# A change to a kernel

A Trainium2 kernel in raw Bass for eight cores. Each change is traced through the code before it is run; then its result is given, and at the end why.

## The inputs

From the reference program:

~~~python
kernel_name = 'mk_sandwich_d1_jaxref_1024_da24b4'
~~~

The reference program's inputs, by name, type and shape, before any split over the cores:

~~~text
L0_attn_input_sequence: float32 [16, 4096, 1024]
L0_attn_steps_raw: float32 [256]
L0_attn_G_raw: float32 [256]
L0_attn_A_raw: float32 [256]
L0_attn_B_mat: float32 [256, 1024, 2]
L0_attn_C_mat: float32 [1024, 256, 2]
L0_attn_D_vec: float32 [1024]
L0_ffn_w1: float32 [4096, 1024]
L0_ffn_b1: float32 [4096]
L0_ffn_w2: float32 [1024, 4096]
L0_ffn_b2: float32 [1024]
~~~

## The kernel

This version passes the check below. Parts that the changes do not touch are left out, as marked.

~~~python
import numpy as np
from contextlib import ExitStack
import concourse.bass as bass
import concourse.mybir as mybir
from concourse.bass_utils import run_bass_kernel_spmd
F32 = mybir.dt.float32
BF16 = mybir.dt.bfloat16
FP16 = mybir.dt.float16
FP8 = mybir.dt.float8e4
AF = mybir.ActivationFunctionType
ALU = mybir.AluOpType
H = 1024
P = 256
HF = 4096
T = 512
# ... lines 16 to 18 left out
FIRST = 2
# ... lines 20 to 25 left out
    def did(self, *name):
        self.n += 1
        if name:
            self.at[name] = self.n
        return self.n
# ... lines 31 to 34 left out
class Dry:
    def op(self, *args, **kwargs):
        return self
    wait_ge = then_inc = copy = matmul = transpose = activation = dma_start = op
    tensor_copy = tensor_tensor = tensor_scalar = tensor_relu = reciprocal = memset = op
    tensor_tensor_scan = scalar_tensor_tensor = bn_stats = bn_aggr = tensor_reduce = op
def build_program(nc: bass.Bass, L=4096, SEQS=2):
    NCH = L // T
    NU = NCH * SEQS
# ... lines 44 to 49 left out
    d_D = nc.dram_tensor("D_vec", [H], F32, kind="ExternalInput").ap()
    d_w1 = nc.dram_tensor("w1", [HF, H], F32, kind="ExternalInput").ap()
    d_b1 = nc.dram_tensor("b1", [HF], F32, kind="ExternalInput").ap()
    d_w2 = nc.dram_tensor("w2", [H, HF], F32, kind="ExternalInput").ap()
    d_b2 = nc.dram_tensor("b2", [H], F32, kind="ExternalInput").ap()
    d_id = nc.dram_tensor("ident", [128, 128], F32, kind="ExternalInput").ap()
    d_out = nc.dram_tensor("out", [SEQS, L, H], F32, kind="ExternalOutput").ap()
# ... lines 57 to 59 left out
    with es:
        def sb(name, shape, dt):
            return es.enter_context(nc.sbuf_tensor(name, shape, dt))
        cB = sb("cB", [128, 8 * 512], BF16)
        cC = sb("cC", [128, 4 * H], BF16)
        gab = sb("gab", [128, 4 * T], F32)
        gG = sb("gG", [128, 4 * T], F32)
        drep = sb("drep", [128, H], BF16)
        b2rep = sb("b2rep", [128, H], F32)
        a2rep = sb("a2rep", [128, H], F32)
        b1col = sb("b1col", [128, 32], F32)
        a1col = sb("a1col", [128, 32], F32)
        w1r = [sb(f"w1r{r}", [128, 8 * 512], FP8) for r in range(3)]
        w2r = sb("w2r", [128, 32 * H], FP8)
        gel = sb("gel", [128, 32 * T], FP16)
        XS = sb("xs", [128, NSLOT * H], F32)
        id16 = XS.ap().bitcast(BF16)[:, 14 * H:14 * H + 128]
        id32 = XS[:, 7 * H + 64:7 * H + 192]
        pv = XS[:, 7 * H + 192:7 * H + 240]
        a2acc = XS[:, 7 * H + 240:7 * H + 272]
        a2col = XS[:, 7 * H + 272:7 * H + 280]
        xl = [sb(f"xl{r}", [128, H], F32) for r in range(2)]
        pool = [sb(f"pool{r}", [128, H], F32) for r in range(3)]
        n1tm = sb("n1tm", [128, 4 * H], BF16)
        n1fm = sb("n1fm", [128, 8 * T], BF16)
        n2fm = sb("n2fm", [128, 8 * T], BF16)
        n2tm = [sb(f"n2tm{r}", [128, H], BF16) for r in range(2)]
        U = sb("u", [128, 4 * T], F32)
        ys = sb("ys", [128, 4 * T], BF16)
        raw = sb("raw", [128, 4 * 12], F32)
        mv = sb("mv", [128, 16 * 2], F32)
        te = sb("te", [128, 16], F32)
        rsn = sb("rsn", [128, 16 * 2], F32)
        mhalf = sb("mhalf", [128, 2], F32)
        half = sb("half", [128, 2], F32)
        wst = [sb(f"wst{r}", [128, H], F32) for r in range(3)]
        cAT = sb("cAT", [128, 4], F32)
        cST = sb("cST", [128, 4], F32)
        cBT = sb("cBT", [128, 4], F32)
        dlc = [sb(f"dlc{s}", [128, 4], F32) for s in range(SEQS)]
        dls = [sb(f"dls{s}", [128, 4], F32) for s in range(SEQS)]
        pce = sb("pce", [128, 4], F32)
        pse = sb("pse", [128, 4], F32)
        tt1 = sb("tt1", [128, 4], F32)
        tt2 = sb("tt2", [128, 4], F32)
        tt3 = sb("tt3", [128, 4], F32)
        tt4 = sb("tt4", [128, 4], F32)
        pb = [es.enter_context(nc.psum_tensor(f"pb{r}", [128, 512], F32)) for r in range(2)]
        pcm = [es.enter_context(nc.psum_tensor(f"pc{r}", [128, 1024], F32)) for r in range(2)]
        ptf = [es.enter_context(nc.psum_tensor(f"pt{r}", [128, 512], F32)) for r in range(2)]
        pt = [p.ap().bitcast(BF16) for p in ptf]
        def sem(name):
            return es.enter_context(nc.semaphore(name))
        pe_done = sem("pe_done")
        dve_done = sem("dve_done")
        act_done = sem("act_done")
        gp_done = sem("gp_done")
        d_par = sem("d_par")
        d_BC = [sem("d_B"), sem("d_C")]
        d_wst = [sem(f"d_wst{r}") for r in range(12)]
        d_w1w = [sem(f"d_w1w{r}") for r in range(3)]
        d_w1s = [sem(f"d_w1r{r}") for r in range(3)]
        d_xl = [sem(f"d_xl{r}") for r in range(2)]
        d_xs = [sem(f"d_xs{r}") for r in range(NSLOT)]
        d_st = [sem(f"d_st{r}") for r in range(NSLOT)]
# ... lines 125 to 132 stand in the diff
        slots8 = XS.ap().bitcast(FP8)
        BANK = {}
        def stage(j):
            if j < 32:
                return stageF[:, (j % 8) * H:(j % 8 + 1) * H]
# ... lines 138 to 140 left out
        def turned(p):
            return slots8[:, (4 + p % 3) * 4 * H:(5 + p % 3) * 4 * H]
        def by_dve(j):
            return j >= 32 and j % 2 == 0
        def slot(u, m):
            k = (4 * u + m) % NSLOT
            return XS[:, k * H:(k + 1) * H]
# ... lines 148 to 177 left out
        def sp_program(e):
# ... lines 179 to 210 left out
            def load_w1(n):
                if n >= 8 * min(FIRST + 1, NU):
                    return
                if n >= 3:
                    e.wait_ge(pe_done, E_["f1", (n - 3) // 8, ((n - 3) % 8) * 4 + 3])
# ... lines 216 to 221 left out
            def load_cw(u, p):
                if u > FIRST or p >= 5:
                    e.wait_ge(pe_done, E_["f1", u, 4 * p + 3])
                elif p >= 3:
                    e.wait_ge(pe_done, E_["f2", u - 1, 3])
                if u == FIRST and p == 0:
                    for r in range(3):
                        e.wait_ge(d_cw[r], 16 * len(range(r, 8, 3)))
                e.dma_start(out=RING[p], in_=s_cw[p, :, :].rearrange("q (k j) -> q k j", k=8)).then_inc(d_rg[p], 16)
            def load_rw(u, p):
# ... lines 232 to 249 stand in the diff
            e.dma_start(out=pool[0][4:6, 0:128], in_=d_A.rearrange("(h p) -> h p", p=128)).then_inc(d_par, 16)
            e.dma_start(out=pool[0][32:64, 0:128], in_=d_b1.rearrange("(a p) -> a p", p=128)).then_inc(d_par, 16)
            e.dma_start(out=pool[2][0:1, :], in_=d_D[None, :]).then_inc(d_par, 16)
            e.dma_start(out=XS[0:1, 6 * H:7 * H], in_=d_b2[None, :]).then_inc(d_par, 16)
# ... lines 254 to 271 left out
            for j in range(32, 64):
# ... lines 273 to 277 left out
                if j in (36, 39, 44, 49, 54, 59):
                    load_w1((36, 39, 44, 49, 54, 59).index(j) + 3)
                if j == 35 and NU > 1:
# ... lines 281 to 288 stand in the diff
                load_w1(n)
            if NU > 2:
                load_xl(2, 0)
# ... lines 292 to 311 stand in the diff
                if NU > 2:
                    load_xs(2, 0)
# ... lines 314 to 328 left out
                    load_xl(3, 2)
                    load_xl(3, 3)
# ... lines 331 to 353 stand in the diff
                v, w = u + 1, u + 2
                if u == FIRST:
# ... lines 356 to 376 left out
                if u == FIRST:
# ... lines 378 to 384 left out
                if u == FIRST:
# ... lines 386 to 392 left out
                if w < NU:
                    load_xl(w, 2)
# ... lines 395 to 412 stand in the diff
                load_rw(v, 0)
                load_rw(v, 1)
# ... lines 415 to 566 left out
        def pe_program(e):
            used = []
            wn = [0]
            def bank(*name):
# ... lines 571 to 580 stand in the diff
            def eight(srcs, *name):
                b = bank(*name)
                for k in range(8):
                    tr = e.transpose(pt[b][:, k * 128:(k + 1) * 128], srcs[k], id16)
                tr.then_inc(pe_done, 1)
                E_.did(*name)
            def four(srcs, *name):
                b = bank(*name)
                for k in range(4):
                    tr = e.transpose(ptf[b][:, k * 128:(k + 1) * 128], srcs[k], id32[:, :])
                tr.then_inc(pe_done, 1)
# ... lines 592 to 599 left out
            def t1(v, i):
                e.wait_ge(act_done, A_["ap", 1, v, i])
                eight([n1tm[:, i * H + k * 128:i * H + (k + 1) * 128] for k in range(8)], "t1", v, i)
# ... lines 603 to 613 stand in the diff
                    e.wait_ge(dve_done, V_["mix", 0, b + 2])
                elif v >= 2:
# ... lines 616 to 618 left out
                for k in range(8):
                    mm = e.matmul(bps(v, b), cB[:, k * 512 + b * 128:k * 512 + (b + 1) * 128],
                                  n1fm[:, k * T:(k + 1) * T], start=(k == 0), stop=(k == 7))
                mm.then_inc(pe_done, 1)
                E_.did("bu", v, b)
            def c_tile(v, m):
# ... lines 625 to 628 left out
                elif v >= FIRST + 2:
# ... lines 630 to 636 left out
                for kb in range(4):
                    for ng in range(2):
                        mm = e.matmul(pcm[m % 2][:, ng * 512:(ng + 1) * 512],
                                      ys[:, kb * T + m * 128:kb * T + (m + 1) * 128],
                                      cC[:, kb * H + ng * 512:kb * H + (ng + 1) * 512],
# ... lines 642 to 644 left out
            def ffn1(u, hb):
                g = 8 * u + hb // 4
                hbq = hb % 4
                if hbq == 0 and u > FIRST:
                    e.wait_ge(d_rg[hb // 4], 32 * (u - FIRST))
# ... lines 650 to 659 left out
                else:
                    e.wait_ge(dve_done, V_["a2rep"])
# ... lines 662 to 669 stand in the diff
                                  n2fm[:, k * T:(k + 1) * T], start=(k == 0), stop=(k == 7))
                mm.then_inc(pe_done, 1)
                E_.did("f1", u, hb)
            def ffn2(u, m, hb):
# ... lines 674 to 684 left out
                for ng in range(2):
                    mm = e.matmul(pcm[m % 2][:, ng * 512:(ng + 1) * 512],
                                  gel[:, hb * T + m * 128:hb * T + (m + 1) * 128],
                                  w2r[:, hb * H + ng * 512:hb * H + (ng + 1) * 512],
# ... lines 689 to 692 left out
            def product(u, t, name):
                X, Z, Y = pcm[t][:, 0:512], pcm[t][:, 512:1024], ptf[t][:, :]
                dst = {"p1": X, "p6": X, "p7": X, "p2": Z, "p4": Z, "p5": Y, "p3": Y}[name]
                half, m = {"p1": (0, t), "p2": (1, t), "p5": (0, t + 2), "p6": (0, t),
                           "p3": (1, t), "p7": (0, t + 2), "p4": (1, t + 2)}[name]
                if name == "p1":
# ... lines 699 to 701 left out
                    elif u > FIRST:
                        e.wait_ge(dve_done, V_["c21", u - 1, t])
                    else:
# ... lines 705 to 712 stand in the diff
                    e.wait_ge(act_done, A_["s5", u, t])
                elif name == "p7":
# ... lines 715 to 717 left out
                for k in range(16):
                    c = k // 8
                    if k % 8 == 0 and name in ("p5", "p6", "p3", "p7"):
                        e.wait_ge(dve_done, V_[{"p5": "S1", "p6": "S2", "p3": "S4", "p7": "S3"}[name], u, t, c])
                    if k % 8 == 0 and name in PIECE and t == 0:
                        e.wait_ge(d_rg[PIECE[name] + c], 16 * (2 * (u - FIRST) + 1))
                    if name in PIECE:
                        rhs = RING[PIECE[name] + c][:, k % 8, :]
                    else:
                        rhs = w2v[:, {"p1": 0, "p2": 16, "p3": 16}[name] + k, (512 if name == "p3" else 0):][:, 0:512]
                    blk = half * 16 + k
                    mm = e.matmul(dst, gel[:, blk * T + m * 128:blk * T + (m + 1) * 128], rhs,
                                  start=(k == 0 and name in ("p1", "p2", "p5", "p4")), stop=(k == 15),
# ... lines 731 to 736 left out
            e.transpose(pcm[0][:, 0:6], pool[0][0:6, 0:128], id32[0:6, 0:6]).then_inc(pe_done, 1)
            E_.did("ptr")
            e.transpose(pcm[1][:, 0:32], pool[0][32:64, 0:128], id32[32:64, 32:64]).then_inc(pe_done, 1)
# ... lines 740 to 769 left out
            for kphi in range(4):
                for h in range(2):
                    four([cview[:, 4 * h + db, (kphi % 2) * 128:(kphi % 2 + 1) * 128, kphi // 2] for db in range(4)],
                         "cC", kphi, h)
# ... lines 774 to 785 left out
            t3(0, 0)
            t3(0, 1)
            pump(NEARLY - 23)
            t3(0, 2)
            t3(0, 3)
            for hb in range(32):
# ... lines 792 to 797 stand in the diff
                        c_tile(1, (27, 28, 30, 31).index(hb))
            for m in range(4):
                for hb in range(32):
                    ffn2(0, m, hb)
                    if m == 0 and hb == 20:
# ... lines 803 to 805 left out
                            mm = e.matmul(pb[ng][:, :], wst[1][:, 0:128], wst[0][:, ng * 512:(ng + 1) * 512],
                                          start=True, stop=True)
# ... lines 808 to 817 stand in the diff
                    ffn1(u, hb)
                    if v < NU and u < FIRST and hb in (8, 10, 16, 18):
# ... lines 820 to 829 stand in the diff
                for t in range(2):
                    for name in PROD:
                        product(u, t, name)
# ... lines 833 to 838 stand in the diff
                for j in range(wn[0], min(64, wn[0] + n)):
                    for h in range(2):
# ... lines 841 to 847 left out
                        else:
                            db, q = (j - 32) // 4, j % 4
                            if j == 32 and h == 0:
                                e.wait_ge(pe_done, E_["cC", 3, 1])
# ... lines 852 to 854 left out
                        e.activation(dst, ptf[BANK.get(("w", j, h), 0)][:, :].rearrange("q (k j) -> q k j", k=4), AF.Sign,
# ... lines 856 to 859 left out
                    if j < 32:
                        e.activation(stage(j), stage(j), AF.Abs, scale=1.0 / H,
                                     accum_out=a1col[:, j:j + 1]).then_inc(act_done, 1)
                    else:
# ... lines 864 to 871 stand in the diff
            def b_out(k):
                e.wait_ge(pe_done, E_["cB", k])
                e.copy(cB.ap().rearrange("q (k j) -> q k j", k=8)[:, :, k * 128:(k + 1) * 128],
                       pt[BANK.get(("cB", k), 0)].rearrange("q (k j) -> q k j", k=8)).then_inc(act_done, 1)
                A_.did("evac", "cB", k)
            def c_out(k, h):
                e.wait_ge(pe_done, E_["cC", k, h])
                e.activation(cC[:, k * H + h * 512:k * H + (h + 1) * 512], ptf[BANK.get(("cC", k, h), 0)][:, :], AF.Identity,
                             scale=-1.0 if k >= 2 else 1.0).then_inc(act_done, 1)
                A_.did("evac", "cC", k, h)
            def b_scale(h):
                e.wait_ge(dve_done, V_["fscale"])
                e.wait_ge(d_BC[0], 32)
                e.activation(n2fm[:, h * 2048:(h + 1) * 2048], bcF[:, h * 2048:(h + 1) * 2048], AF.Identity,
# ... lines 886 to 893 left out
            def n1(v, i):
                if v >= 1:
# ... lines 896 to 909 stand in the diff
            def last(u, m):
                apply(4, u, m, pool[qix(u, m)][:, :], pool[qix(u, m)][:, :])
            def keep(u, t, what):
                src, m, ng = {"s1": (pcm[t][:, 0:512], t, 0), "s5": (ptf[t][:, :], t + 2, 1),
                              "s2": (pcm[t][:, 0:512], t, 1), "s3": (pcm[t][:, 0:512], t + 2, 0)}[what]
                e.wait_ge(pe_done, E_["f2", u, t, {"s1": "p1", "s5": "p5", "s2": "p6", "s3": "p7"}[what]])
                if what == "s1" and t == 0:
                    e.wait_ge(dve_done, V_["out", u - 1, 3 if u > FIRST else 2])
# ... lines 918 to 921 left out
                elif what in ("s1", "s5"):
                    e.wait_ge(dve_done, V_["out", u - 1, 3 if u == FIRST else 1 if what == "s1" else 2])
                e.copy(pool[qix(u, m)][:, ng * 512:(ng + 1) * 512], src).then_inc(act_done, 1)
                A_.did(what, u, t)
            def gelu(u, hb):
                e.wait_ge(pe_done, E_["f1", u, hb])
# ... lines 928 to 936 left out
            e.copy(drep[:, :], pcm[1][:, :]).then_inc(act_done, 1)
# ... lines 938 to 942 left out
            e.copy(b2rep[:, :], pcm[0][:, :]).then_inc(act_done, 1)
# ... lines 944 to 968 left out
            n2(0, 0)
            pump(1)
            mixed(0, 3)
            n2(0, 1)
            pump(NEARLY - 23)
            n2(0, 2)
            n2(0, 3)
            for hb in range(32):
# ... lines 977 to 979 left out
                if hb:
                    pump(2 if hb % 4 == 0 else 1)
# ... lines 982 to 987 stand in the diff
                        mixed(1, 1)
            if NU > 1:
# ... lines 990 to 994 left out
            if NU > 1:
                n2(1, 0)
                n2(1, 1)
# ... lines 998 to 1009 stand in the diff
                for hb in range(32):
                    gelu(u, hb)
                    if hb == 3:
                        last(u - 1, 3 if u <= FIRST else 1)
                    if hb == 6 and u > FIRST:
                        last(u - 1, 3)
                    mx, nx = ((13, 15, 22, 24), (17, 19, 28, 30)) if u < FIRST else ((15, 17, 22, 24), (18, 20, 26, 28))
                    if v < NU and hb in mx:
# ... lines 1018 to 1048 stand in the diff
            e.wait_ge(gp_done, G_["ln", 4, NU - 1, 3])
            for ng in (1, 0):
# ... lines 1051 to 1053 left out
        def dve_program(e):
            sn = [0]
            M, A, S = ALU.mult, ALU.add, ALU.subtract
            def after(mark):
                e.wait_ge(dve_done, mark)
            def tt(out, in0, in1, op, *name):
                if V_.n:
                    e.wait_ge(dve_done, V_.n)
                e.tensor_tensor(out, in0, in1, op).then_inc(dve_done, 1)
                return V_.did(*name)
# ... lines 1064 to 1068 left out
            def cp(out, in_, *name):
                if V_.n:
                    e.wait_ge(dve_done, V_.n)
                e.tensor_copy(out, in_).then_inc(dve_done, 1)
                return V_.did(*name)
# ... lines 1074 to 1084 left out
            def evac(dst, *name):
                e.wait_ge(pe_done, E_[name])
                e.tensor_copy(dst, pt[BANK.get(name, 0)].rearrange("q (k j) -> q k j", k=8)).then_inc(dve_done, 1)
# ... lines 1088 to 1117 left out
                    stats(1, v, i, xl[k % 2])
# ... lines 1119 to 1128 stand in the diff
                return U[:, (b % 2) * T:(b % 2 + 1) * T]
            def u2(b):
                return U[:, (2 + b % 2) * T:(3 + b % 2) * T]
            def umul(v, b):
                e.wait_ge(pe_done, E_["bu", v, b])
# ... lines 1134 to 1136 left out
                e.tensor_tensor(u1(b), bps(v, b), gab[:, hp * T:(hp + 1) * T], M).then_inc(dve_done, 1)
                V_.did("u1", v, b)
                e.tensor_tensor(u2(b), bps(v, b), gab[:, (2 + hp) * T:(3 + hp) * T], M).then_inc(dve_done, 1)
                V_.did("u", v, b)
            def tail(v, b):
                s, hp = v % SEQS, b % 2
                after(V_["u1", v, b])
                e.tensor_tensor_scan(u1(b), u1(b), u1(b), dlc[s][:, b:b + 1], A, ALU.bypass).then_inc(dve_done, 1)
                V_.did("sc1", v, b)
                after(V_["u", v, b])
                e.tensor_tensor_scan(u2(b), u2(b), u2(b), dls[s][:, b:b + 1], A, ALU.bypass).then_inc(dve_done, 1)
                V_.did("sc2", v, b)
                after(V_["sc1", v, b])
                e.tensor_copy(pce[:, b:b + 1], u1(b)[:, T - 1:T]).then_inc(dve_done, 1)
                V_.did("pce", v, b)
                after(V_["sc2", v, b])
                e.tensor_copy(pse[:, b:b + 1], u2(b)[:, T - 1:T]).then_inc(dve_done, 1)
                V_.did("pse", v, b)
                after(V_["pce", v, b])
                e.tensor_tensor(u1(b), u1(b), gG[:, hp * T:(hp + 1) * T], M).then_inc(dve_done, 1)
                V_.did()
                after(V_["pse", v, b])
                e.tensor_tensor(u2(b), u2(b), gG[:, (2 + hp) * T:(3 + hp) * T], M).then_inc(dve_done, 1)
                after(V_.did())
                if b == 0 and v >= 1:
                    e.wait_ge(pe_done, E_["c", v - 1, 3])
                e.tensor_tensor(ys[:, b * T:(b + 1) * T], u1(b), u2(b), A).then_inc(dve_done, 1)
                V_.did("ys", v, b)
            def carry(v):
                s = v % SEQS
                tt(tt1[:, :], cAT[:, :], pce[:, :], M)
                tt(tt2[:, :], cST[:, :], pse[:, :], M)
                tt(tt3[:, :], cAT[:, :], pse[:, :], M)
                tt(tt4[:, :], cBT[:, :], pce[:, :], M)
                tt(dlc[s][:, :], tt1[:, :], tt2[:, :], A)
                tt(dls[s][:, :], tt3[:, :], tt4[:, :], S)
            def mix(v, m):
                q = pool[pix(v, m)]
                e.wait_ge(pe_done, E_["c", v, m])
                after(V_["dt", v, m])
                if v == 1 and m == 3:
# ... lines 1178 to 1182 left out
                elif 2 <= v <= FIRST and m >= 2:
                    after(V_["x1", v, 0] if m == 2 else V_["x1", v - 1, 3])
                elif 2 <= v <= FIRST:
# ... lines 1186 to 1188 left out
                elif v == FIRST + 1:
                    after(V_["out", v - 2, 3])
                elif v > FIRST:
                    after(V_["out", v - 2, 2 - m])
                e.tensor_tensor(q[:, :], pcm[m % 2][:, :], n1tm[:, m * H:(m + 1) * H], A).then_inc(dve_done, 1)
                after(V_.did("mix", v, m))
                stats(3, v, m, q)
            def x1(v, m):
# ... lines 1197 to 1199 left out
                e.tensor_tensor(slot(v, m), slot(v, m), pool[pix(v, m)][:, :], A).then_inc(dve_done, 1)
                after(V_.did("x1", v, m))
                stats(2, v, m, slot(v, m))
            def ev(u, m):
# ... lines 1204 to 1209 left out
                e.tensor_tensor(q[:, :], pcm[m % 2][:, :], a2rep[:, :], M).then_inc(dve_done, 1)
                after(V_.did("evA", u, m))
                e.tensor_tensor(q[:, :], q[:, :], b2rep[:, :], A).then_inc(dve_done, 1)
                after(V_.did())
                stats(4, u, m, q)
            def out(u, m):
# ... lines 1216 to 1218 left out
                e.tensor_tensor(slot(u, m), slot(u, m), pool[qix(u, m)][:, :], A).then_inc(dve_done, 1)
                V_.did("out", u, m)
            def sum1(u, t, c):
                e.wait_ge(act_done, A_["gelu", u, 23 + 8 * c])
                e.tensor_tensor(gv(0, t + 2, c), gv(0, t + 2, c), gv(1, t + 2, c), A).then_inc(dve_done, 1)
                V_.did("S1", u, t, c)
            def sum2(u, t):
                for c in range(2):
                    e.wait_ge(pe_done, E_["f2", u, t, "p1", c])
                    after(V_["S1", u, t, c])
                    e.tensor_tensor(gv(0, t, c), gv(0, t + 2, c), gv(0, t, c), S).then_inc(dve_done, 1)
                    V_.did("S2", u, t, c)
            def sum4(u, t):
                for c in range(2):
                    e.wait_ge(pe_done, E_["f2", u, t, "p2", c])
                    after(V_["S2", u, t, c])
                    e.tensor_tensor(gv(1, t, c), gv(1, t, c), gv(0, t, c), S).then_inc(dve_done, 1)
                    V_.did("S4", u, t, c)
            def sum3(u, t):
                for c in range(2):
                    e.wait_ge(pe_done, E_["f2", u, t, "p5", c])
                    e.tensor_tensor(gv(0, t + 2, c), gv(1, t + 2, c), gv(0, t, c), S).then_inc(dve_done, 1)
                    V_.did("S3", u, t, c)
            def scaled(u, m, ng):
# ... lines 1243 to 1245 left out
                e.tensor_tensor(q, q, a2rep[:, ng * 512:(ng + 1) * 512], M).then_inc(dve_done, 1)
                after(V_.did())
                e.tensor_tensor(q, q, b2rep[:, ng * 512:(ng + 1) * 512], A).then_inc(dve_done, 1)
# ... lines 1249 to 1258 left out
            def c11(u, t):
                q = pool[qix(u, t)][:, 0:512]
                e.wait_ge(act_done, A_["s1", u, t])
                e.wait_ge(pe_done, E_["f2", u, t, "p2"])
                e.tensor_tensor(q, pcm[t][:, 512:1024], q, A).then_inc(dve_done, 1)
                V_.did("c11", u, t)
            def c12(u, t):
# ... lines 1266 to 1268 left out
                e.tensor_tensor(q, ptf[t][:, :], q, A).then_inc(dve_done, 1)
                V_.did("c12", u, t)
            def c22(u, t):
                q = pool[qix(u, t + 2)]
                e.wait_ge(act_done, A_["s3", u, t])
                e.tensor_tensor(q[:, 512:1024], q[:, 0:512], q[:, 512:1024], A).then_inc(dve_done, 1)
                V_.did("c22", u, t)
            def c21(u, t):
# ... lines 1277 to 1279 left out
                e.tensor_tensor(q, pcm[t][:, 512:1024], q, A).then_inc(dve_done, 1)
                V_.did("c21", u, t)
            ms(ys[0:1, 1024:1152], 1.0)
            for s in range(SEQS):
                ms(dlc[s][:, :], 0.0)
                ms(dls[s][:, :], 0.0)
            e.wait_ge(d_par, 112)
            ms(pool[0][0:1, 128:256], 1.0)
            cp(id16, id32[:, :], "id16")
            cp(ys[0:1, 0:1024], pool[2][0:1, :], "drow")
            e.wait_ge(pe_done, E_["ptr"])
            cp(pv[:, 0:6], pcm[0][:, 0:6], "pv")
            e.wait_ge(pe_done, E_["b1tr"])
            cp(b1col[:, 0:32], pcm[1][:, 0:32], "b1col")
# ... lines 1294 to 1297 left out
            mul("S", "tmpa", "steps")
            ts(pva("S"), pva("S"), 1.0, None, A, ALU.bypass)
            rc(pva("r2"), pva("S"), "r2")
# ... lines 1301 to 1310 left out
            ts(pva("alpha"), pva("alpha"), 1.99, None, M, ALU.bypass)
            tt(pva("tau"), pva("r2"), pva("alpha"), S)
            ts(pva("tau"), pva("tau"), 1.0, None, A, ALU.bypass)
# ... lines 1314 to 1340 left out
            while w_ < T:
# ... lines 1342 to 1347 left out
                e.tensor_tensor(tt1[:, 0:2], g4[:, 1, :, w_ - 1], pva("ns2"), M).then_inc(dve_done, 1)
                b0 = V_.did()
                for k in range(2):
                    e.tensor_tensor(t1v[:, k, :, :], g4[:, k, :, 1:1 + n], cw.to_broadcast([128, 2, n]), M).then_inc(dve_done, 1)
                    V_.did()
                e.tensor_tensor(t2v[:, 1, :, :], g4[:, 0, :, 1:1 + n], bw.to_broadcast([128, 2, n]), M).then_inc(dve_done, 1)
                V_.did()
                after(b0)
                e.tensor_tensor(t2v[:, 0, :, :], g4[:, 1, :, 1:1 + n],
                                tt1[:, 0:2].unsqueeze(2).to_broadcast([128, 2, n]), M).then_inc(dve_done, 1)
                V_.did()
                after(V_.n)
                e.tensor_tensor(g4[:, :, :, w_:w_ + n], t1v, t2v, A).then_inc(dve_done, 1)
# ... lines 1361 to 1363 left out
            for h in range(2):
                rb = pvh("r", h).to_broadcast([128, T])
                e.tensor_tensor_scan(scw[:, h * T:(h + 1) * T], rb, rb, pvh("rinv", h), M, ALU.bypass).then_inc(dve_done, 1)
# ... lines 1367 to 1385 left out
            for h in range(2):
# ... lines 1387 to 1390 left out
                e.scalar_tensor_tensor(G1h, Bh, pvh("w2cr", h), big[:, 0:T], M, A).then_inc(dve_done, 1)
# ... lines 1392 to 1394 left out
                e.scalar_tensor_tensor(G2h, Bh, pvh("ss2", h), big2[:, 0:T], M, S).then_inc(dve_done, 1)
# ... lines 1396 to 1470 left out
            for db in range(8):
                e.tensor_scalar(wst[0][:, db * 128:(db + 1) * 128], id32[:, :], a2col[:, db:db + 1], None,
                                M, ALU.bypass).then_inc(dve_done, 1)
# ... lines 1474 to 1628 left out
            for ng in (1, 0):
                c0, c1 = ng * 512, (ng + 1) * 512
                e.wait_ge(act_done, A_["ap", 4, NU - 1, 3, ng])
                e.tensor_tensor(slot(NU - 1, 3)[:, c0:c1], slot(NU - 1, 3)[:, c0:c1], pool[0][:, c0:c1], A).then_inc(dve_done, 1)
# ... lines 1633 to 1673 left out
~~~

## The check

Each version is built for the chip and then run in the instruction-level simulator with its race detector on. The run must end, and the outputs must be finite and agree with the reference within bounds. A version can fail by a data race, a semaphore race, a deadlock, NaN or inf, wrong values, a read of memory that it has not written, or a refusal by the build. The simulator fills memory that was never written with NaN and refuses most reads of bytes that still belong to an earlier tile. The race detector takes semaphore waits and drains, with what follows from them, as order. Queue order serves between TensorE's matmuls and transposes, except in the row-tile case below; on another engine it does not order a compute instruction's write after an earlier compute instruction's read, whatever the distance. It also counts as data races, when nothing orders them, two engines on one PSUM bank and 32-partition quadrant, reads included; two matmuls from different row tiles of one tiling mode into one bank and quadrant; and two Pool instructions in which different Q7 cores both read or both write the same 16 partitions, the cores being counted from each operand's start partition. A wait on an engine's compute instruction covers its earlier compute instructions. Most reads of SBUF or PSUM bytes last written under another tensor's name are refused, padding included.

## Change 1, to the kernel above

~~~diff
--- before.py
+++ after.py
@@ -125,8 +125,6 @@
         d_end = [sem(f"d_end{r}") for r in range(2)]
         d_cw = [sem(f"d_cw{r}") for r in range(3)]
         d_rg = [sem(f"d_rg{r}") for r in range(8)]
-        d_t1 = sem("d_t1")
-        d_t3 = [sem(f"d_t3{r}") for r in range(2)]
         E_, V_, A_, G_ = Tally(), Tally(), Tally(), Tally()
         stageF = gel.ap().bitcast(F32)
         bcF = w2r.ap().bitcast(F32)
@@ -232,18 +230,6 @@
                 if u < NU:
                     e.wait_ge(pe_done, E_["f2", u - 1, 1, ("p5", "p6", "p7", "p4")[p // 2]])
                     e.dma_start(out=RING[p], in_=s_w1[p, :, :].rearrange("q (k j) -> q k j", k=8)).then_inc(d_rg[p], 16)
-            def turn1(w, i):
-                e.wait_ge(act_done, A_["ap", 1, w, i])
-                if i == 0:
-                    e.wait_ge(pe_done, E_["bu", w - 1, 3])
-                e.dma_start(out=n1fm.ap().rearrange("q (k j) -> q k j", k=8)[:, :, i * 128:(i + 1) * 128],
-                            in_=n1tm[:, i * H:(i + 1) * H], transpose=True).then_inc(d_t1, 16)
-            def turn3(v, m):
-                e.wait_ge(act_done, A_["ap", 2, v, m])
-                if m == 0:
-                    e.wait_ge(pe_done, E_["f1", v - 1, 31])
-                e.dma_start(out=n2fm.ap().rearrange("q (k j) -> q k j", k=8)[:, :, m * 128:(m + 1) * 128],
-                            in_=n2tm[m % 2][:, :], transpose=True).then_inc(d_t3[m % 2], 16)
             e.dma_start(out=id32[:, :], in_=d_id).then_inc(d_par, 16)
             e.dma_start(out=pool[0][0:2, 0:128], in_=d_steps.rearrange("(h p) -> h p", p=128)).then_inc(d_par, 16)
             e.dma_start(out=pool[0][2:4, 0:128], in_=d_G.rearrange("(h p) -> h p", p=128)).then_inc(d_par, 16)
@@ -281,8 +267,6 @@
                     load_xl(1, 2)
                 if j == 36 and NU > 1:
                     load_xl(1, 3)
-                if j in (37, 38, 42, 43) and NU > 1:
-                    turn1(1, (37, 38, 42, 43).index(j))
                 if j in (45, 46, 47) and NU > 1:
                     load_xs(1, j - 45)
             for n in (9, 10):
@@ -292,20 +276,9 @@
                 load_xl(2, 1)
                 load_xl(2, 2)
                 load_xl(2, 3)
-                turn1(2, 0)
-                turn1(2, 1)
-            if NU > 1:
-                turn3(1, 0)
-                turn3(1, 1)
+            if NU > 1:
                 load_xs(1, 3)
-            if NU > 2:
-                turn1(2, 2)
-                turn1(2, 3)
-            if NU > 1:
-                turn3(1, 2)
             store(0, 0)
-            if NU > 1:
-                turn3(1, 3)
             store(0, 1)
             if NU > 1:
                 store(0, 2)
@@ -331,23 +304,10 @@
                 keep_cw(1)
                 for n in range(16, 19):
                     load_w1(n)
-                if NU > 3:
-                    turn1(3, 0)
-                    turn1(3, 1)
-                if NU > 2:
-                    turn3(2, 0)
-                    turn3(2, 1)
-                if NU > 3:
-                    turn1(3, 2)
-                    turn1(3, 3)
-                if NU > 2:
-                    turn3(2, 2)
                 keep_cw(2)
                 keep_cw(3)
                 store(1, 0)
                 keep_cw(4)
-                if NU > 2:
-                    turn3(2, 3)
                 store(1, 1)
                 keep_cw(5)
             for u in range(FIRST, NU):
@@ -395,18 +355,9 @@
                     load_xl(w, 3)
                 if u > FIRST:
                     load_cw(u, 4)
-                if w < NU:
-                    turn1(w, 0)
-                    turn1(w, 1)
                 load_cw(u, 5)
                 load_cw(u, 6)
-                if w < NU:
-                    turn1(w, 2)
-                    turn1(w, 3)
                 load_cw(u, 7)
-                for m in range(4):
-                    if v < NU:
-                        turn3(v, m)
                 if u == NU - 1:
                     continue
                 store(u, 0)
@@ -571,10 +522,10 @@
                 n = len(used)
                 if n >= 2 and used[n - 2][0] == "w":
                     e.wait_ge(act_done, A_[("wsgn",) + used[n - 2][1:]])
-                elif n >= 2 and used[n - 2][0] in ("cB", "cC") or n >= 2 and used[n - 2][:2] == ("t1", 0):
+                elif n >= 2 and used[n - 2][:2] == ("t3", 0):
+                    e.wait_ge(dve_done, V_[("evac",) + used[n - 2]])
+                elif n >= 2:
                     e.wait_ge(act_done, A_[("evac",) + used[n - 2]])
-                elif n >= 2:
-                    e.wait_ge(dve_done, V_[("evac",) + used[n - 2]])
                 used.append(name)
                 BANK[name] = n % 2
                 return n % 2
@@ -603,11 +554,41 @@
             def t3(v, m):
                 e.wait_ge(act_done, A_["ap", 2, v, m])
                 eight([n2tm[m % 2][:, k * 128:(k + 1) * 128] for k in range(8)], "t3", v, m)
+            def t1w(w, i):
+                u = w - 2
+                if i == 0:
+                    e.wait_ge(act_done, A_["evac", "t3", u, 3])
+                elif i == 1 and u > FIRST:
+                    e.wait_ge(dve_done, V_["c12", u - 1, 1])
+                elif i >= 2:
+                    e.wait_ge(act_done, A_["evac", "t1", w, i - 2])
+                e.wait_ge(act_done, A_["ap", 1, w, i])
+                BANK["t1", w, i] = i % 2
+                for k in range(8):
+                    tr = e.transpose(pt[i % 2][:, k * 128:(k + 1) * 128],
+                                     n1tm[:, i * H + k * 128:i * H + (k + 1) * 128], id16)
+                tr.then_inc(pe_done, 1)
+                E_.did("t1", w, i)
+            def t3w(v, m):
+                u = v - 1
+                b = 1 if m < 2 else 0
+                if m == 0 and u + 2 < NU:
+                    e.wait_ge(act_done, A_["evac", "t1", u + 2, 3])
+                elif m == 0:
+                    e.wait_ge(dve_done, V_["c12", u - 1, 1])
+                elif m == 2:
+                    e.wait_ge(dve_done, V_["c12", u, 0])
+                else:
+                    e.wait_ge(act_done, A_["evac", "t3", v, m - 1])
+                e.wait_ge(act_done, A_["ap", 2, v, m])
+                BANK["t3", v, m] = b
+                for k in range(8):
+                    tr = e.transpose(pt[b][:, k * 128:(k + 1) * 128], n2tm[m % 2][:, k * 128:(k + 1) * 128], id16)
+                tr.then_inc(pe_done, 1)
+                E_.did("t3", v, m)
             def b_group(v, b):
-                if b == 0 and v == 0:
-                    e.wait_ge(act_done, A_["evac", "t1", 0, 3])
-                elif b == 0:
-                    e.wait_ge(d_t1, 64 * v)
+                if b == 0:
+                    e.wait_ge(act_done, A_["evac", "t1", v, 3])
                 if b >= 2:
                     e.wait_ge(dve_done, V_["u", v, b - 2])
                 elif v == 1:
@@ -662,8 +643,7 @@
                 if hb == 0 and u == 0:
                     e.wait_ge(dve_done, V_["evac", "t3", 0, 3])
                 elif hb == 0:
-                    e.wait_ge(d_t3[0], 32 * u)
-                    e.wait_ge(d_t3[1], 32 * u)
+                    e.wait_ge(act_done, A_["evac", "t3", u, 3])
                 w = flat(w1r[g % 3]) if u <= FIRST else RING[hb // 4]
                 for k in range(8):
                     mm = e.matmul(pb[hb % 2][:, :], w[:, k, hbq * 128:(hbq + 1) * 128],
@@ -705,8 +685,13 @@
                         e.wait_ge(dve_done, V_["evA", u - 1, 2 + t])
                 elif name == "p2" and t == 0:
                     e.wait_ge(act_done, A_["gelu", u, 31])
-                elif name == "p5" and u > FIRST:
-                    e.wait_ge(dve_done, V_["c12", u - 1, t])
+                elif name == "p5":
+                    if u > FIRST:
+                        e.wait_ge(dve_done, V_["c12", u - 1, t])
+                    if t == 0 and u + 2 < NU:
+                        e.wait_ge(act_done, A_["evac", "t1", u + 2, 2])
+                    elif t == 1 and u + 1 < NU:
+                        e.wait_ge(act_done, A_["evac", "t3", u + 1, 1])
                 elif name == "p6":
                     e.wait_ge(act_done, A_["s1", u, t])
                 elif name == "p3":
@@ -792,6 +777,8 @@
                 ffn1(0, hb)
                 pump(2 if hb % 4 == 0 else 1)
                 if NU > 1:
+                    if hb in (8, 9, 13, 14):
+                        t1(1, (8, 9, 13, 14).index(hb))
                     if hb in (15, 16, 18, 20):
                         b_group(1, (15, 16, 18, 20).index(hb))
                     if hb in (27, 28, 30, 31):
@@ -808,10 +795,17 @@
                         mm.then_inc(pe_done, 1)
                         E_.did("a2rep")
                     if NU > 2:
+                        if m == 1 and hb in (4, 10, 20, 28):
+                            t1(2, (4, 10, 20, 28).index(hb))
                         if m == 2 and hb in (4, 16):
                             b_group(2, (4, 16).index(hb))
                         if m == 3 and hb in (0, 12):
                             b_group(2, 2 + (0, 12).index(hb))
+                    if NU > 1:
+                        if m == 2 and hb in (10, 24):
+                            t3(1, (10, 24).index(hb))
+                        if m == 3 and hb in (6, 20):
+                            t3(1, 2 + (6, 20).index(hb))
             for u in range(1, NU):
                 v, w = u + 1, u + 2
                 for hb in range(32):
@@ -820,10 +814,18 @@
                         c_tile(v, (8, 10, 16, 18).index(hb))
                     if v < NU and u >= FIRST and hb in (12, 14, 18, 20):
                         c_tile(v, (12, 14, 18, 20).index(hb))
+                    if w < NU and u >= FIRST and hb in (21, 23, 29, 31):
+                        t1w(w, (21, 23, 29, 31).index(hb))
+                    if w < NU and u < FIRST and hb in (21, 23, 31):
+                        t1(w, (21, 23, 31).index(hb))
                 if u < FIRST:
                     for m in range(4):
                         for hb in range(32):
                             ffn2(u, m, hb)
+                            if w < NU and (m, hb) == (0, 4):
+                                t1(w, 3)
+                            if v < NU and (m, hb) in ((1, 14), (1, 28), (2, 10), (2, 24)):
+                                t3(v, ((1, 14), (1, 28), (2, 10), (2, 24)).index((m, hb)))
                             if w < NU and (m, hb) in ((1, 8), (1, 20), (2, 4), (2, 16)):
                                 b_group(w, ((1, 8), (1, 20), (2, 4), (2, 16)).index((m, hb)))
                     continue
@@ -833,6 +835,8 @@
                         if w < NU:
                             if (t, name) in ((0, "p3"), (0, "p4"), (1, "p2"), (1, "p6")):
                                 b_group(w, ((0, "p3"), (0, "p4"), (1, "p2"), (1, "p6")).index((t, name)))
+                        if v < NU and name in ("p2", "p6"):
+                            t3w(v, 2 * t + ("p2", "p6").index(name))
         def act_program(e):
             wn = [0]
             def pump(n):
@@ -864,8 +868,17 @@
                         e.activation(stage(j), stage(j), AF.Abs, accum_out=a2acc[:, j - 32:j - 31]).then_inc(act_done, 1)
                     A_.did("wabs", j)
                 wn[0] = min(64, wn[0] + n)
+            def t3_out(v, m):
+                e.wait_ge(pe_done, E_["t3", v, m])
+                if m == 0:
+                    e.wait_ge(pe_done, E_["f1", v - 1, 31])
+                e.copy(n2fm.ap().rearrange("q (k j) -> q k j", k=8)[:, :, m * 128:(m + 1) * 128],
+                       pt[BANK.get(("t3", v, m), 0)].rearrange("q (k j) -> q k j", k=8)).then_inc(act_done, 1)
+                A_.did("evac", "t3", v, m)
             def t1_out(v, i):
                 e.wait_ge(pe_done, E_["t1", v, i])
+                if v >= 1 and i == 0:
+                    e.wait_ge(pe_done, E_["bu", v - 1, 3])
                 e.copy(n1fm.ap().rearrange("q (k j) -> q k j", k=8)[:, :, i * 128:(i + 1) * 128],
                        pt[BANK.get(("t1", v, i), 0)].rearrange("q (k j) -> q k j", k=8)).then_inc(act_done, 1)
                 A_.did("evac", "t1", v, i)
@@ -896,14 +909,10 @@
                     e.wait_ge(dve_done, V_["mix", v - 1, i])
                 apply(1, v, i, n1tm[:, i * H:(i + 1) * H], slot(0, i) if v == 0 else xl[(4 * v + i) % 2][:, :])
             def n2(v, m):
-                if m >= 2 and v >= 1:
-                    e.wait_ge(d_t3[m % 2], 32 * v - 16)
-                elif v >= 2:
-                    e.wait_ge(d_t3[m % 2], 32 * (v - 1))
-                elif m >= 2:
-                    e.wait_ge(pe_done, E_["t3", 0, m - 2])
-                elif v == 1:
-                    e.wait_ge(pe_done, E_["t3", 0, m + 2])
+                if m >= 2:
+                    e.wait_ge(pe_done, E_["t3", v, m - 2])
+                elif v >= 1:
+                    e.wait_ge(pe_done, E_["t3", v - 1, m + 2])
                 apply(2, v, m, n2tm[m % 2][:, :], slot(v, m))
             def mixed(v, m):
                 apply(3, v, m, pool[pix(v, m)][:, :], pool[pix(v, m)][:, :])
@@ -982,6 +991,8 @@
                 if NU > 1:
                     if hb in (5, 6, 10, 11):
                         n1(1, (5, 6, 10, 11).index(hb))
+                    if hb in (8, 9, 13, 14):
+                        t1_out(1, (8, 9, 13, 14).index(hb))
                     if hb == 29:
                         mixed(1, 0)
                     if hb == 31:
@@ -998,12 +1009,19 @@
             last(0, 0)
             if NU > 2:
                 n1(2, 2)
+                t1_out(2, 0)
                 n1(2, 3)
-            if NU > 1:
+                t1_out(2, 1)
+                t1_out(2, 2)
+                t1_out(2, 3)
+            last(0, 1)
+            if NU > 1:
+                t3_out(1, 0)
                 n2(1, 2)
-            last(0, 1)
-            if NU > 1:
+                t3_out(1, 1)
                 n2(1, 3)
+                t3_out(1, 2)
+                t3_out(1, 3)
             last(0, 2)
             for u in range(1, NU):
                 v, w = u + 1, u + 2
@@ -1018,31 +1036,47 @@
                         mixed(v, mx.index(hb))
                     if w < NU and hb in nx:
                         n1(w, nx.index(hb))
+                    if w < NU and u >= FIRST and hb in (22, 24, 30, 31):
+                        t1_out(w, (22, 24, 30, 31).index(hb))
+                    if w < NU and u < FIRST and hb in (22, 24, 31):
+                        t1_out(w, (22, 24, 31).index(hb))
                 if v < NU:
                     n2(v, 0)
                     n2(v, 1)
                 if u < FIRST:
+                    if w < NU:
+                        t1_out(w, 3)
                     last(u, 0)
                     if v < NU:
+                        t3_out(v, 0)
                         n2(v, 2)
+                        t3_out(v, 1)
+                        n2(v, 3)
+                        t3_out(v, 2)
                     last(u, 1)
                     if v < NU:
-                        n2(v, 3)
+                        t3_out(v, 3)
                     last(u, 2)
                     continue
                 keep(u, 0, "s1")
                 if v < NU:
+                    t3_out(v, 0)
                     n2(v, 2)
                 keep(u, 0, "s5")
                 keep(u, 0, "s2")
                 if v < NU:
+                    t3_out(v, 1)
                     n2(v, 3)
                 keep(u, 0, "s3")
                 last(u, 0)
                 keep(u, 1, "s1")
+                if v < NU:
+                    t3_out(v, 2)
                 last(u, 2)
                 keep(u, 1, "s5")
                 keep(u, 1, "s2")
+                if v < NU:
+                    t3_out(v, 3)
                 keep(u, 1, "s3")
             last(NU - 1, 1)
             k = 15
@@ -1119,10 +1153,7 @@
             def n2fm_in(v, m):
                 evac(n2fm.ap().rearrange("q (k j) -> q k j", k=8)[:, :, m * 128:(m + 1) * 128], "t3", v, m)
             def dterm(v, i):
-                if v == 0:
-                    e.wait_ge(pe_done, E_["t1", 0, i])
-                elif i == 0:
-                    e.wait_ge(d_t1, 64 * v)
+                e.wait_ge(pe_done, E_["t1", v, i])
                 e.tensor_tensor(n1tm[:, i * H:(i + 1) * H], drep[:, :], n1tm[:, i * H:(i + 1) * H], M).then_inc(dve_done, 1)
                 V_.did("dt", v, i)
             def u1(b):
~~~

### Trace

**1. The hunks, in order.**
- Semaphores: `d_t1` and `d_t3` go.
- SP: `turn1`, `turn3` (DMA transposes n1tm→n1fm, n2tm→n2fm) and all their calls go. Loads and stores remain.
- `bank`: the evacuation wait is on DVE for `("t3",0)`, otherwise on ACT.
- PE: new `t1w`, `t3w` transpose into `pt[0/1]` with `id16`. `b_group` and `ffn1` wait on ACT "evac" marks. `p5` gets extra waits because Y is `ptf[t]`.
- PE schedule: t1(1) in ffn1(0); t1(2), t3(1) in ffn2(0); t1(3), t3(2) in u=1; t1w/t3w for u>=2.
- ACT: `t3_out` and a wider `t1_out` copy `pt` into n2fm and n1fm. `n2` waits on PE marks.
- DVE: `dterm` waits `E_["t1", v, i]`.

**2. Waits that left with the removed blocks.** `turn1` carried the waits ap1(w,i) and bu(w-1,3). `turn3` carried ap2(v,m) and f1(v-1,31). The first of each pair is now in `t1w`/`t3w`/`t1`/`t3`. The second is in `t1_out` (`if v >= 1 and i == 0: ... E_["bu", v - 1, 3]`) and `t3_out` (`E_["f1", v - 1, 31]`). The n1fm and n2fm overwrites stay guarded.

**3. Is n2tm reused too early?** `n2(v,m)` for m>=2 waits `E_["t3", v, m - 2]`, and for m<2 waits `E_["t3", v - 1, m + 2]`. Both are the PE reads of buffer m%2, so this closes.

**4. Is n1tm scaled in place before it is transposed?** `dterm(v,i)` waits `E_["t1", v, i]`, incremented by the eighth transpose. PE completes matmuls in order, so this covers the first seven.

**5. PSUM slots of the fast path, u=3, w=5.**
- `t1w(5,0)`, bank 0, waits evac t3(3,3), the last user of bank 0. Y of t=0 was cleared by c12(2,0), which t3w(3,2) awaited.
- `t1w(5,1)`, bank 1, waits c12(2,1).
- i=2 and i=3 wait evac of i-2.
- p5 at t=0 waits evac t1(5,2), bank 0. `t3w(4,0)`, bank 1, waits evac t1(5,3). p5 at t=1 waits evac t3(4,1), bank 1. `t3w(4,2)`, bank 0, waits c12(3,0).
- For u=2, i=1 has no wait of its own, but i=0 waited evac t3(2,3), which follows t3(2,2) on ACT.

The banks are separated, given that PROD (left out) runs p5 after p2 and before p6. The order of p2 and p5 affects liveness only.

**6. Circular waits, hb 21 to 31 at u>=2.** PE transposes at 21, 23, 29, 31 need n1 at ACT 18, 20, 26, 28. ACT evacuates at 22, 24, 30, 31, each at or after its transpose. i=2 needs the evacuation at 22, i=3 the one at 24. No cycle appears there. In ffn1(0), t1(1,0) at hb 8 waits for the "w" evacuation two bank uses back. Whether ACT has pumped that j before its `t1_out` depends on lines 977–979 and the early pumps, which are left out.

**7. Who holds the identity that the new transposes read?** All of `t1`, `t3`, `t1w`, `t3w` pass `id16`. Its definition is `id16 = XS.ap().bitcast(BF16)[:, 14 * H:14 * H + 128]`. XS is fp32, so bf16 columns 14H to 14H+127 are fp32 columns 7H to 7H+63, the first 256 bytes of slot 7 in each partition. It is written once by `cp(id16, id32[:, :], "id16")`.

Does anything else take slot 7? `slot(u, m)` gives k = (4u+m) % NSLOT. NSLOT itself is not printed, but XS must reach past 7H, so NSLOT >= 8. For u=1, m=3, k = 7 for every such NSLOT. `load_xs(1, 3)` is called after `load_xl(2, 3)`; it is the load of that slot, kept apart from `load_xs(1, j - 45)` for m = 0..2. `x1(1,3)` then writes `slot(1,3)` in place, and `out(1,3)` again. Slot 7 is x data from then on.

**8. Which reads of id16 come after that load could start?** Before the change the printed PE transposes through `id16` are for chunk 0 and the setup, and the later turns were DMA. Now t1(2,0) runs at ffn2(0, m=1, hb=4), t3(1,0) at m=2, hb=10, and every t1w/t3w for the rest of the run.

**9. Is the load ordered against those reads?** The body of `load_xs` is unprinted. SP reaches it after `load_xl(2,1..3)`. The diff adds no SP wait for t1(2,·) or t3(1,·), and removes `turn1(2,0)`, `turn1(2,1)` and `turn3(1,0)`, `turn3(1,1)` just ahead of the call.

The load cannot be held until the last such read. t3(1,3) waits `A_["ap", 2, 1, 3]`, which is `apply(2, 1, 3, ..., slot(1, 3))`, an ACT read of the loaded slot. So the load must land before t3(1,3), which then takes x bits instead of the identity.

On the other side, t1(2,0) waits on ap1(2,0) and on an old bank evacuation. Neither names `d_xs` or x1(1,3). So the read of `id16` by t1(2,0) and the write of slot 7 by the DMA have no visible order. The Trainium skill's overview page says engines run in parallel and synchronize only through semaphores.

**10. Could a hidden wait turn the race into plain wrong data?** A load ordered before t1(2,0) would leave x bits as the identity, with wrong values or NaN from the low halves. Slot 7 is also reloaded in later chunks (with eight slots, chunk 3 next), and t1w has no wait on those writes. Unordered pairs recur there as well.

**11. Remaining places.** The ACT copies have legal operands (bf16 PSUM read to SBUF). The bf16 transposes write 1024 contiguous columns, 2048 bytes, one bank.

**12. Weighing.** Bank, buffer and product ordering hold on the printed lines. The identity does not survive: its bytes belong to `slot(1, 3)`. The corruption is certain; what is met first should be the detector seeing PE reads of `id16` unordered with the DMA or DVE writes of that slot. Wrong values or NaN may follow on a chip if a hidden wait orders them, and a stall in the unseen pump counts is a lesser possibility. The forecast is a data race.

Verdict before the run: it fails with a data race (chance of passing: 4 in 100).

### Result

The version failed with a data race.

~~~text
RaceCondition: Single-core race (core 0)
READ(xs) without proper synchronization with prior op WRITE(xs) that updates d_xs7 to 16, but this READ only waited on d_xs7 >= 0. The prior op is SDMA packets on HWDGE queue of SP (qSPDynamicHW) engines 0,1,2,3,4,5,6,7,8,9,10,11,12,13,14,15 (#108 on engine 0).
Prior Instruction I-20621 :  SP DMACopy out=[dt.float32@xs_set+7168:[[8192, 128], [1, 1024]]] in=[dt.float32@x_set+4587520:[[1024, 128], [1, 1024]]] queue=qSPDynamicHW mode=Copy oob_is_err=True cce_op=AluOpType.bypass single_packet=False ant_dge_precooked=True  update:S[d_xs7]+=16
Current Instruction I-1486 :  PE Matmult out=[dt.bfloat16@pt0_set:[[1024, 128], [1, 128]]] in=[dt.bfloat16@xs_set+14336:[[16384, 128], [1, 128]], dt.bfloat16@n1tm_set:[[4096, 128], [1, 128]]] start_tensor_calc=True stop_tensor_calc=True is_transpose=True tile_size=(128, 128) tile_position=(0, 0) 
~~~

## Trying a fix

Steps 7 to 9 found it: the DMA I-20621 fills xs from column 7168, raising d_xs7 to 16, and PE I-1486 reads id16 there, bf16 column 14336, having waited for 0. The identity needs bytes no chunk reuses; waiting on d_xs7 would only deliver x data.

~~~diff
--- before.py
+++ after.py
@@ -74,5 +74,5 @@
         gel = sb("gel", [128, 32 * T], FP16)
         XS = sb("xs", [128, NSLOT * H], F32)
-        id16 = XS.ap().bitcast(BF16)[:, 14 * H:14 * H + 128]
+        id16 = sb("id16", [128, 128], BF16)[:, :]
         id32 = XS[:, 7 * H + 64:7 * H + 192]
         pv = XS[:, 7 * H + 192:7 * H + 240]
~~~

The copy marked "id16" now fills its own tensor, which no slot load, x1 or out touches, so every transpose reads the identity. The cost is 256 bytes per partition. The printed tensors total 228320 bytes of 229376 before padding, so 1056 remain, unless the build reserves some. The hidden pump counts could still cause a deadlock at t1(1, 0), and the earlier load of slot 7 rests on the hidden body of load_xs. Both seem less likely than a pass. Chance of passing: 86 in 100.

The patched version was refused by the build.

~~~text
AssertionError: ran out of SBUF while allocating tensor tt1 (dt.float32[128, 4]); need 16B, have 16B (base=229328, top=229344)
  line 1701, in kernel: build_program(nc)
  line 103, in build_program: tt1 = sb("tt1", [128, 4], F32)
  line 62, in sb: return es.enter_context(nc.sbuf_tensor(name, shape, dt))
~~~

### A second try, on top of the first

The first cause is not refuted, since the build stopped before any run, but the patch fell short on space. The message puts the base at 229328 and the top at 229344: tt1 needs 16 bytes and is refused with exactly 16 left, so its start was likely rounded up to a multiple of 32. The forecast counted 1056 spare bytes before padding. Each [128, 4] fp32 tensor holds 16 bytes and then costs 32. With tt1 at 229344, tt4 would end at 229456, 112 bytes too far. A repair has to free 112 bytes and keep the identity's own tensor. The ten small tensors dlc, dls, pce, pse and tt1 to tt4 become slices of one tensor of 160 bytes; their printed uses are all slices, which a view also takes.

~~~diff
--- before.py
+++ after.py
@@ -97,12 +97,8 @@
         cST = sb("cST", [128, 4], F32)
         cBT = sb("cBT", [128, 4], F32)
-        dlc = [sb(f"dlc{s}", [128, 4], F32) for s in range(SEQS)]
-        dls = [sb(f"dls{s}", [128, 4], F32) for s in range(SEQS)]
-        pce = sb("pce", [128, 4], F32)
-        pse = sb("pse", [128, 4], F32)
-        tt1 = sb("tt1", [128, 4], F32)
-        tt2 = sb("tt2", [128, 4], F32)
-        tt3 = sb("tt3", [128, 4], F32)
-        tt4 = sb("tt4", [128, 4], F32)
+        small = sb("small", [128, 24 + 8 * SEQS], F32)
+        pce, pse, tt1, tt2, tt3, tt4 = [small[:, 4 * k:4 * k + 4] for k in range(6)]
+        dlc = [small[:, 24 + 4 * s:28 + 4 * s] for s in range(SEQS)]
+        dls = [small[:, 24 + 4 * (SEQS + s):28 + 4 * (SEQS + s)] for s in range(SEQS)]
         pb = [es.enter_context(nc.psum_tensor(f"pb{r}", [128, 512], F32)) for r in range(2)]
         pcm = [es.enter_context(nc.psum_tensor(f"pc{r}", [128, 1024], F32)) for r in range(2)]
~~~

Counting back nine steps of 32 from pse, which ends at 229328, cAT starts at 229056. With cAT, cST and cBT the base becomes 229152, and the 160 bytes end at 229312, 32 under the top. The slices do not overlap, so their waits stay enough. Left-out lines may treat one of these names as a tensor rather than a view, and the hidden pump counts and load_xs remain untested; a pass is still likelier. Chance of passing: 83 in 100.

The patched version passed the check.

The run shows that the tensors now fit and that the check finds no race, deadlock or wrong value in the patched version, which was not run on a chip. The patch cures: it gives up 256 bytes per partition and ten separate allocations, but no overlap. The first hunk alone was refused; the second was not built alone. "Counting back nine steps of 32 from pse" is off: from its start, 229312, eight steps reach 229056. `cAT`, `cST` and `cBT` could have joined the slices.

## Why change 1 failed

The rule that decides it, from the overview page, is that separate engines are ordered only through semaphores. Before the change the printed `id16` transposes ended with chunk 0, and on SP `load_w1(10)` waits `E_["f1", 0, 31]` ahead of `load_xs(1, 3)`. By the code a chip would be harmed: `t3(1, 3)` would take x data for its identity (not run). By the message's numbers the build seems to round each small tensor's start up to 32 bytes, but padding alone does not explain the refusal. Up to the end of `pse` the printed tensors, with the new `id16`, take 228512 bytes and the padding 176, which makes 228688. The message's base of 229328 is 640 higher, for something that is not printed, and its top is 32 under 229376.

The trace in hindsight. Steps 7 to 9 decided it, and they hold. The message's row stride of 8192 makes NSLOT 8, so step 10's "chunk 3 next" recounts to 15 % 8 = 7. Its `d_xs7 >= 0` settles step 9's doubt over a hidden wait for the reported read.

Step 9 leaned on the left-out body of `load_xs`, step 6 on unseen pump counts and step 5 on the left-out `PROD`. The patched version passed with all three as they were, so none of them held a second fault that the check finds. Step 12's wrong values or NaN were not run.

To carry over. When a DMA transpose is replaced by a TensorE transpose, check that the identity's bytes still hold the identity at the new, later reads; a setup constant parked in a buffer slot lasts only until the first write to its bytes by anything else. Before giving it a tensor of its own, count the space with padding and with whatever the build or left-out lines also take.
